# A change to a kernel

A Trainium2 kernel in raw Bass. Each change is traced through the code before it is run; then its result is given, and at the end why.

## The inputs

The reference program's inputs, by name, type and shape:

~~~text
x: float32 [8, 512, 256]
ctx_1024: float32 [8, 64, 256]
condB_tau: float32 [8]
fside_BxS2_0: float32 [8, 64]
condB_pt: float32 [8]
_lenS2: int32 [8]
L0_xcond_Wq: float32 [256, 256]
L0_xcond_bq: float32 [256]
L0_xcond_Wk: float32 [256, 256]
L0_xcond_bk: float32 [256]
L0_xcond_Wv: float32 [256, 256]
L0_xcond_bv: float32 [256]
L0_xcond_Wo: float32 [256, 256]
L0_xcond_bo: float32 [256]
L0_ffn_gate_w: float32 [256, 8]
L0_ffn_w1: float32 [8, 256, 512]
L0_ffn_b1: float32 [8, 512]
L0_ffn_ln1_g: float32 [8, 512]
L0_ffn_ln1_b: float32 [8, 512]
L0_ffn_w2: float32 [8, 512, 256]
L0_ffn_b2: float32 [8, 256]
L0_ffn_ln_g: float32 [256]
L0_ffn_ln_b: float32 [256]
L1_xcond_Wq: float32 [256, 256]
L1_xcond_bq: float32 [256]
L1_xcond_Wk: float32 [256, 256]
L1_xcond_bk: float32 [256]
L1_xcond_Wv: float32 [256, 256]
L1_xcond_bv: float32 [256]
L1_xcond_Wo: float32 [256, 256]
L1_xcond_bo: float32 [256]
L1_ffn_W1: float32 [256, 1024]
L1_ffn_b1: float32 [1024]
L1_ffn_quantum_phases: float32 [1024]
L1_ffn_quantum_weights_real: float32 [1024]
L1_ffn_quantum_weights_imag: float32 [1024]
L1_ffn_W2: float32 [1024, 256]
L1_ffn_b2: float32 [256]
L2_xcond_W_a: float32 [256, 256]
L2_xcond_W_c: float32 [256, 512]
L2_ffn_router_w: float32 [8, 256]
L2_ffn_w1: float32 [8, 1024, 256]
L2_ffn_b1: float32 [8, 1024]
L2_ffn_w2: float32 [8, 256, 1024]
L2_ffn_b2: float32 [8, 256]
L3_xcond_Wq: float32 [256, 256]
L3_xcond_bq: float32 [256]
L3_xcond_Wk: float32 [256, 256]
L3_xcond_bk: float32 [256]
L3_xcond_Wv: float32 [256, 256]
L3_xcond_bv: float32 [256]
L3_xcond_Wo: float32 [256, 256]
L3_xcond_bo: float32 [256]
L3_ffn_w_gate: float32 [1024, 256]
L3_ffn_w_up: float32 [1024, 256]
L3_ffn_w_down: float32 [256, 1024]
~~~

## The kernel

This version passes the check below. Parts that the changes do not touch are left out, as marked.

~~~python
from contextlib import ExitStack
import numpy as np
import concourse.bass as bass
from concourse import mybir
F32 = mybir.dt.float32
BF16 = mybir.dt.bfloat16
I32 = mybir.dt.int32
U32 = mybir.dt.uint32
ALU = mybir.AluOpType
ACT = mybir.ActivationFunctionType
AX = mybir.AxisListType
P = 128
NB, SEQ, D = 8, 512, 256
TPB = SEQ // P
NT = NB * TPB
DC = D // P
S = 64
H, DK = 16, 16
HPC = H // DC
GROUPS, GP = 2, P // 2
HPG = GP // DK
GW = HPG * S
DSPLIT = 3
VW = DK + 1
E, TOPK = 8, 2
F0, F1, F2, F3 = 512, 1024, 1024, 1024
NTILES = TOPK * NT + E
CAP = (NT + 1) * P
EPS = 1e-5
MAGIC = 1.5 * 2.0 ** 23
TWO_PI = 2.0 * np.pi
WINDOW, DEV_POW = 16.0, 128.0
C_ID, C_TRI, C_ONE = 0, P, 2 * P
C_HM = 3 * P
C_SPLIT = C_HM + HPG
# ... lines 36 to 57 left out
def wait_pos(eng, sem, value):
    if not (isinstance(value, int) and value <= 0):
        eng.wait_ge(sem, value)
def over_batches(eng, step, count=NB):
# ... lines 62 to 73 left out
def is_first(b):
    return isinstance(b, int) and b == 0
class Core:
    def __init__(self, nc, ctx, a):
        self.nc, self.a = nc, a
        self.stale = []
        sem = lambda n: ctx.enter_context(nc.semaphore(n))
        self.zeroed, self.padded = sem("zeroed"), sem("padded")
        self.scattered = [sem(f"scattered{s}") for s in range(2)]
        self.g_in = [sem(f"g_in{r}") for r in range(RING)]
# ... lines 84 to 86 left out
        sb = lambda n, s, d=F32: ctx.enter_context(nc.sbuf_tensor(n, s, d))
        self.x = sb("x_res", [P, NT * D])
        self.cst = sb("cst", [P, C_N])
        self.stats = sb("stats", [P, NT, 6])
        self.mean = sb("mean", [P, NT])
        self.rstd = sb("rstd", [P, NT])
        self.half = sb("half", [P, NT])
        self.lnt = sb("lnt", [P, 3, NT])
# ... lines 95 to 100 stand in the diff
        self.wt = [sb(f"wt{j}", [P, NT]) for j in range(TOPK)]
# ... lines 102 to 108 stand in the diff
        return self.x[:, bass.ds(n * D, D)]
RING = 4
BANK = 512
def scoped(k):
    nc, taken = k.nc, [0]
    ctx = ExitStack()
    sb = lambda n, s, d=F32: ctx.enter_context(nc.sbuf_tensor(n, s, d))
    def ps(name, shape, dtype=F32):
# ... lines 117 to 124 left out
    def sem(name):
        handle = ctx.enter_context(nc.semaphore(name))
        k.stale.append(handle)
        return handle
    return ctx, sb, ps, sem
def clear_stale(k, pool, own):
# ... lines 131 to 137 left out
        numbers = numbers[n:]
def load_stage(nc, k):
# ... lines 140 to 224 stand in the diff
        self.taken, self.chain, self.var, self.done = (sem(name + n) for n in ("_st", "_ch", "_var", "_rstd"))
    def statistics(self, dve, n, at=None):
        at = self.k.xt(n) if at is None else at
        dve.bn_stats(self.k.stats[:, bass.ds(n, 1), :], at).then_inc(self.taken, 1)
    def moments(self, dve, b):
        k, ch = self.k, self.chain
        tiles = bass.ds(b * TPB, TPB)
        me, ve, mo, vo = (k.stats[:, tiles, j] for j in (1, 2, 4, 5))
        d, m2, v = (k.lnt[:, j, tiles] for j in range(3))
        mean = k.mean[:, tiles]
        dve.wait_ge(self.taken, (b + 1) * TPB)
        dve.tensor_tensor(d, me, mo, ALU.subtract).then_inc(ch, 1)
        dve.tensor_tensor(m2, ve, vo, ALU.add).then_inc(ch, 1)
        dve.tensor_tensor(mean, me, mo, ALU.add).then_inc(ch, 1)
# ... lines 239 to 241 left out
        dve.tensor_scalar(m2, m2, 1.0 / D, EPS, ALU.mult, ALU.add).then_inc(ch, 1)
        dve.wait_ge(ch, 5 * b + 5)
        dve.tensor_tensor(v, v, m2, ALU.add).then_inc(self.var, 1)
    def root(self, pool, b):
        k, tiles = self.k, bass.ds(b * TPB, TPB)
# ... lines 247 to 253 stand in the diff
        self.before = 32 * (NT // RING) * k.gathers
# ... lines 255 to 260 stand in the diff
            wait_pos(pool, self.whole, n - RING + 1)
            for j in range(TOPK):
                pool.indirect_dma_start(
                    out=self.got[j][t][:, :], out_offset=None, in_=self.k.ys[:, :],
                    in_offset=bass.IndirectOffsetOnAxis(ap=self.k.pos[j][:, n:n + 1], axis=0)
                ).then_inc(self.k.g_in[t], 16)
    def add(self, dve, b):
# ... lines 268 to 290 stand in the diff
            dve.wait_ge(self.whole, n + 1)
            self.norm.statistics(dve, n)
        self.norm.moments(dve, b)
ATT_LOADS = 8
def load_attention(eng, k, L):
    for c in "qkvo":
        eng.dma_start(k.att_w[c][:, :, :], k.a[f"L{L}_xcond_W{c}"]).then_inc(k.att_in, 16)
    for c, t in zip("qkvo", k.att_b):
        src = k.a[f"L{L}_xcond_b{c}"]
        eng.dma_start(t[:, :], src if c in "qk" else src.partition_broadcast(P)).then_inc(k.att_in, 16)
def attention(nc, k, L):
    ctx, sb, ps, sem = scoped(k)
    a = k.a
    nm = f"a{L}_"
    W = DC * GW
    SLOTS = HPC // 2
# ... lines 307 to 314 stand in the diff
        dl = [sb(f"{nm}dl{s}", [P, S], BF16) for s in range(2)]
        va = [sb(f"{nm}va{s}", [P, H // 2, 2, DK]) for s in range(2)]
# ... lines 317 to 322 left out
        sc_b = [ps(f"{nm}sc{c}", [P, W]) for c in range(2)]
        tr_b = [ps(f"{nm}tr{c}", [P, SLOTS, P]) for c in range(2)]
# ... lines 325 to 352 stand in the diff
                pool.wait_ge(va_zero, 3)
# ... lines 354 to 382 stand in the diff
                def turn(b, c):
                    if c == 0:
                        pe.wait_ge(z_done, b + 1)
                        pe.wait_ge(k_done, b + 1)
                        pe.wait_ge(v_done, b + 1)
                    else:
                        pe.wait_ge(drained, DRAINS * b + 1)
                    for i in range(TPB):
                        mm = pe.transpose(pr_b[:, i * P:(i + 1) * P], z[:, i, c * P:(c + 1) * P], k.ident)
                    mm.then_inc(filled, 1)
                def queries(b, c):
                    pe.wait_ge(drained, DRAINS * b + 2 + c)
                    for kk in range(DC):
# ... lines 396 to 411 stand in the diff
                    groups = [slice(g * GP, (g + 1) * GP) for g in range(GROUPS)]
                    for rows, bank in zip(groups, sc_b):
# ... lines 414 to 437 left out
                def project(n, pairs, t):
                    pe.wait_ge(o_norm, pairs)
                    wait_pos(pe, x_added, n)
                    for c in range(DC):
# ... lines 442 to 463 stand in the diff
                            for i in range(SLOTS):
                                at = (g * SLOTS + i) * P
                                mm = pe.transpose(tr_b[g][:, i, :], pr[t % 2][:, at:at + P], k.ident)
# ... lines 467 to 551 stand in the diff
                            pr_b[:, None, c * S:(c + 1) * S].to_broadcast([P, HPG, S]), bk[:, c:c + 1],
                            k.cst[:, C_HM:C_HM + HPG, None].to_broadcast([P, HPG, S]), ALU.add, ALU.mult)
                    v.then_inc(k_done, 1)
                def drain_values(b, s):
                    dve.wait_ge(filled, FILLS * b + KV)
                    wait_pos(dve, o_ps, 2 * (b - 1))
                    for j in range(2):
# ... lines 559 to 565 stand in the diff
                    wide = [bank[:, :].rearrange("p (h l) -> p h l", h=HPC) for bank in sc_b]
# ... lines 567 to 569 left out
                    for g in range(GROUPS):
                        dve.wait_ge(s_max, 2 * n + g + 1)
                        dve.tensor_tensor(pr[t % 2][:, g * W:(g + 1) * W].rearrange("p (h l) -> p h l", h=HPC), wide[g],
                                          mx[g][:, :, None].to_broadcast([P, HPC, S]),
                                          ALU.subtract).then_inc(s_sub, 1)
                def scale(pair, u):
# ... lines 576 to 578 left out
                def residual(n):
                    dve.wait_ge(y_ps, n + 1)
# ... lines 581 to 624 stand in the diff
                out_norm.moments(dve, NB - 1)
def dispatch(nc, k, L):
    ctx, sb, ps, sem = scoped(k)
    nm = f"r{L}_"
    with ctx:
# ... lines 630 to 638 left out
        lgt, eq, cand, rest, place, prod = (t3(n) for n in ("lgt", "eq", "cand", "rest", "place", "prod"))
# ... lines 640 to 642 left out
        shift, moved = sb(nm + "shift", [P, E]), sb(nm + "moved", [P, NT, E])
        chosen, before = ([t3(f"{n}{s}") for s in range(2)] for n in ("chosen", "before"))
# ... lines 645 to 651 stand in the diff
        bank = [ps(f"{nm}b{s}", [P, DC, SEQ]) for s in range(2)]
# ... lines 653 to 661 stand in the diff
        code_e = bc(k.cst[:, None, C_E:C_E + E])
        region = bc(k.cst[:, None, C_REGION:C_REGION + E])
        with nc.Block() as block:
            @block.sync
            def _(sp):
                sp.dma_start(gate[:, :, :], k.a[f"L{L}_gate"]).then_inc(w_in, 16)
                k.late(sp)
            @block.tensor
            def _(pe):
                def turn(b, s):
                    pe.wait_ge(z_done, b + 1)
# ... lines 673 to 717 left out
            def _(dve):
# ... lines 719 to 726 left out
                def then(n, op):
                    op.then_inc(v, 1)
                    dve.wait_ge(v, n + 1)
                    return n + 1
# ... lines 731 to 820 left out
                dve.wait_ge(gap_exp, 1)
# ... lines 822 to 829 left out
                n = then(n, dve.reciprocal(k.wt[0][:, :], den[:, :]))
# ... lines 831 to 837 stand in the diff
                    for t in range(TPB):
                        n = b * TPB + t
                        for j in range(TOPK):
# ... lines 841 to 852 stand in the diff
ROUTE_STEPS = 21
# ... lines 854 to 871 left out
def experts(nc, k, L):
    ctx, sb, ps, sem = scoped(k)
    a = k.a
    nm = f"e{L}_"
    F = F0 if L == 0 else F2
    FC = F // P
    norm = L == 0
# ... lines 879 to 900 left out
        y_b = ps(nm + "py", [P, 512])
        c_in = sem(nm + "c_in")
        x_in = [sem(f"{nm}x_in{s}") for s in range(2)]
# ... lines 904 to 921 left out
                def step(j, s, first, more):
                    wait_pos(sp, xT_ps, j - 1)
                    row = sp.value_load(k.rows[0:1, bass.ds(j, 1)], min_val=0, max_val=E * CAP)
                    sp.dma_start(xin[s][:, :], k.xs[bass.ds(row, P), :]).then_inc(x_in[s], 16)
# ... lines 926 to 1011 left out
                def centre(j, s):
                    dve.wait_ge(rsq, j + 1)
                    dve.tensor_scalar(h[s][:, :], h[s][:, :], mv[s][:, 0:1], rs[s][:, :],
                                      ALU.subtract, ALU.mult).then_inc(h_ready, 1)
# ... lines 1016 to 1034 left out
                    def root(j, s):
                        pool.wait_ge(var, j + 1)
                        pool.tensor_tensor(rs[s][:, :], ve[s][:, :], k.half[:, 0:1], ALU.pow).then_inc(rsq, 1)
# ... lines 1038 to 1046 left out
def experts_gelu(nc, k):
    ctx, sb, ps, sem = scoped(k)
    a = k.a
    nm = "e2_"
    F, FC = F2, F2 // P
# ... lines 1052 to 1064 left out
        x_in = [sem(f"{nm}x_in{s}") for s in range(2)]
# ... lines 1066 to 1076 left out
                def step(j, s, first, more):
                    wait_pos(sp, xT_ps, j - 1)
                    row = sp.value_load(k.rows[0:1, bass.ds(j, 1)], min_val=0, max_val=E * CAP)
                    sp.dma_start(xin[s][:, :], k.xs[bass.ds(row, P), :]).then_inc(x_in[s], 16)
# ... lines 1081 to 1169 left out
    ctx, sb, ps, sem = scoped(k)
    nm = "c2_"
    with ctx:
        got = [[sb(f"{nm}g{j}_{r}", [P, D]) for r in range(RING)] for j in range(TOPK)]
        before = 32 * (NT // RING) * k.gathers
        k.gathers += 1
        part, whole = sem(nm + "part"), sem(nm + "whole")
# ... lines 1177 to 1201 left out
    ctx, sb, ps, sem = scoped(k)
    nm = "c0_"
    with ctx:
        g = sb(nm + "g", [P, D])
        got = [[sb(f"{nm}g{j}_{r}", [P, D]) for r in range(RING)] for j in range(TOPK)]
        before = 32 * (NT // RING) * k.gathers
        k.gathers += 1
        w_in, scaled, part, whole, u_done, m_done, x_done = (sem(nm + c) for c in ("w_in", "scaled", "part", "whole", "u", "m", "x"))
# ... lines 1210 to 1213 left out
            def _(sp):
                sp.dma_start(g[:, :], k.a["L0_ffn_ln_g"].partition_broadcast(P)).then_inc(w_in, 16)
# ... lines 1216 to 1243 left out
            def _(act):
                with act.Fori(0, NB) as b:
                    for t in range(TPB):
                        act.wait_ge(k.g_in[t], b * 32 + (32 + before))
                        act.activation(got[0][t][:, :], got[0][t][:, :], ACT.Copy,
                                       scale=k.wt[0][:, bass.ds(b * TPB + t, 1)]).then_inc(scaled, 1)
# ... lines 1250 to 1285 left out
    ctx, sb, ps, sem = scoped(k)
# ... lines 1287 to 1296 left out
        k.arriving = L == 2 and k.next_att is not None
# ... lines 1298 to 1314 left out
def quantum_ffn(nc, k):
    ctx, sb, ps, sem = scoped(k)
    nm = "f1_"
    a = k.a
    HS = 4
    FC = F1 // P
# ... lines 1321 to 1331 left out
        norm = Norm(k, sem, nm + "out")
        w_in, v, sc = k.f1_in, sem(nm + "v"), sem(nm + "sc")
        z_done, b_done, zT_ps, zT_copied, h_ps, u_done, near_done, frac, sine, mixed, q_done, y_ps, x_added = (
            sem(nm + n) for n in ("z", "b", "zT_ps", "zT_copied", "h_ps", "u", "near", "frac", "sine",
                                  "mixed", "q", "y_ps", "x"))
# ... lines 1337 to 1340 left out
                def bias(b):
                    pool.wait_ge(z_done, b + 1)
                    xs = k.x[:, bass.ds(b * (TPB * D), TPB * D)].rearrange("p (t d) -> p t d", t=TPB)
                    pool.tensor_tensor(xs, xs, b2[:, None, :].to_broadcast([P, TPB, D]), ALU.add).then_inc(b_done, 1)
# ... lines 1345 to 1355 left out
                def then(op):
                    n[0] += 1
                    op.then_inc(v, 1)
                    dve.wait_ge(v, n[0])
# ... lines 1360 to 1419 left out
                def statistics(b, t):
                    m = b * TPB + t
                    dve.wait_ge(x_added, m + 1)
                    norm.statistics(dve, m)
# ... lines 1424 to 1470 left out
                def step(b, s, after):
                    if after(1):
                        hidden(b + 1, lambda f: copy(b + 2, s) if f == 6 and after(2) else None)
# ... lines 1474 to 1520 left out
    ctx, sb, ps, sem = scoped(k)
    nm = "a2_"
# ... lines 1523 to 1528 left out
        cx = [sb(f"{nm}cx{s}", [P, DC, 2, S]) for s in range(2)]
# ... lines 1530 to 1540 left out
        norm = Norm(k, sem, nm + "out")
        w_in, v, ga = k.win_in, sem(nm + "v"), sem(nm + "ga")
        cx_in = [sem(f"{nm}cx_in{s}") for s in range(2)]
# ... lines 1544 to 1550 left out
            def _(sp):
                def step(b, s, first, last):
                    wait_pos(sp, c_ps, b - 1)
                    for j in range(2):
                        sp.dma_start(cx[s][:, :, j, :],
                                     a["ctxT"][bass.ds(b, 1)].rearrange("b p c l -> p (b c) l")).then_inc(cx_in[s], 16)
                over_batches(sp, step)
# ... lines 1558 to 1560 left out
                def then(op):
                    n[0] += 1
                    op.then_inc(v, 1)
                    dve.wait_ge(v, n[0])
# ... lines 1565 to 1613 left out
                def statistics(b):
                    dve.wait_ge(x_added, b + 1)
                    for t in range(TPB):
                        norm.statistics(dve, b * TPB + t)
                    norm.moments(dve, b)
# ... lines 1619 to 1633 left out
            def _(pool):
                with pool.Fori(0, NB) as b:
                    norm.root(pool, b)
# ... lines 1637 to 1714 left out
def ternary_ffn(nc, k, out):
    ctx, sb, ps, sem = scoped(k)
    nm = "f3_"
    a = k.a
    FC = F3 // P
    with ctx:
# ... lines 1721 to 1753 left out
                    def then(op):
                        n[0] += 1
                        op.then_inc(v, 1)
                        dve.wait_ge(v, n[0])
# ... lines 1758 to 1772 left out
                def _(pe):
                    pe.wait_ge(v, 3)
                    pe.matmul(tb[:, 0:3], k.cst[:, C_ONE:C_ONE + P], wsum[:, :], start=True, stop=True).then_inc(tot_ps, 1)
# ... lines 1776 to 1778 left out
        with nc.Block() as block:
# ... lines 1780 to 1906 left out
            def _(sp):
                def step(b, s, first, last):
                    sp.wait_ge(x_added, b * TPB + TPB)
                    xs = k.x[:, bass.ds(b * (TPB * D), TPB * D)].rearrange("p (t d) -> p t d", t=TPB)
                    sp.dma_start(out[bass.ds(b, 1)].rearrange("b (t p) d -> p (b t) d", p=P), xs).then_inc(stored, 16)
# ... lines 1912 to 1916 left out
        def _(sp):
            load(sp, k)
def store_stage(nc, k, out):
    ctx, sb, ps, sem = scoped(k)
# ... lines 1921 to 1924 left out
            def _(sp):
                for b in range(NB):
                    sp.dma_start(out[b].rearrange("(t p) d -> p t d", p=P),
                                 k.x[:, b * TPB * D:(b + 1) * TPB * D].rearrange("p (t d) -> p t d", t=TPB)
                                 ).then_inc(stored, 16)
                sp.wait_ge(stored, 16 * NB)
def build(nc, a, out, stages="a0 m0 a1 f1 w2 m2 a3 f3"):
    nothing = lambda sp: None
    with ExitStack() as ctx:
# ... lines 1934 to 1950 stand in the diff
                after = [L for L in layers if L > int(st[1])]
# ... lines 1952 to 2059 left out
~~~

## The check

Each version is built for the chip and then run in the instruction-level simulator with its race detector on. The run must end, and the outputs must be finite and agree with the reference within bounds. A version can fail by a data race, a semaphore race, a deadlock, NaN or inf, wrong values, a read of memory that it has not written, or a refusal by the build. The simulator fills memory that was never written with NaN and refuses most reads of bytes that still belong to an earlier tile.

## Change 1, to the kernel above

~~~diff
--- before.py
+++ after.py
@@ -95,6 +95,8 @@
         self.tau = sb("tau", [P, NB])
         self.delta = sb("delta", [P, NB * S], BF16)
         self.ones = sb("ones", [P, P], BF16)
+        self.zero = sb("zero", [P, D])
+        self.x_in, self.small_in = [sem(f"x_in{b}") for b in range(NB)], sem("small_in")
         self.xs = nc.dram_tensor("sorted_in", [E * CAP + P, D], F32, kind="Internal").ap()
         self.ys = nc.dram_tensor("sorted_out", [NTILES * P, D], F32, kind="Internal").ap()
         self.pos = [sb(f"pos{j}", [P, NT], U32) for j in range(TOPK)]
@@ -102,7 +104,7 @@
         self.att_w = {c: sb("att_w" + c, [P, DC, D]) for c in "qkvo"}
         self.att_b = [sb("att_b" + c, [P, DC if c in "qk" else D]) for c in "qkvo"]
         self.att_in, self.att_loads = sem("att_in"), 0
-        self.arriving = self.normed = False
+        self.arriving, self.loading = False, True
         self.f1_in, self.win_in, self.f3_in = sem("f1_in"), sem("win_in"), sem("f3_in")
         self.ident = self.cst[:, C_ID:C_ID + P]
     def xt(self, n):
@@ -140,85 +142,30 @@
     ctx, sb, ps, sem = scoped(k)
     a = k.a
     with ctx:
-        loaded, x_loaded, half_set = sem("ld_small"), sem("ld_x"), sem("ld_half")
-        zero_set = sem("ld_zero_set")
-        zero = sb("ld_zero", [P, D])
-        rest = sb("ld_rest", [P, NB * S])
-        part = [sb(f"ld_part{j}", [P, NB * S], BF16) for j in range(DSPLIT)]
-        ones_set, split = sem("ld_ones"), sem("ld_split")
+        zero_set, ones_set = sem("ld_zero_set"), sem("ld_ones")
         with nc.Block() as block:
             @block.sync
             def _(sp):
                 for b in range(NB):
                     sp.dma_start(k.x[:, b * TPB * D:(b + 1) * TPB * D].rearrange("p (t d) -> p t d", t=TPB),
-                                 a["x"][b].rearrange("(t p) d -> p t d", p=P)).then_inc(x_loaded, 16)
+                                 a["x"][b].rearrange("(t p) d -> p t d", p=P)).then_inc(k.x_in[b], 16)
             @block.scalar
             def _(act):
-                act.dma_start(k.cst[:, :], a["cst"]).then_inc(loaded, 16)
-                act.dma_start(k.tau[:, :], a["tau"].partition_broadcast(P)).then_inc(loaded, 16)
-                act.dma_start(rest[:, :], a["delta"].partition_broadcast(P)).then_inc(loaded, 16)
-                if k.first_att is not None:
-                    load_attention(act, k, k.first_att)
+                act.dma_start(k.cst[:, :], a["cst"]).then_inc(k.small_in, 16)
+                load_attention(act, k, k.first_att)
+                act.dma_start(k.tau[:, :], a["tau"].partition_broadcast(P)).then_inc(k.small_in, 16)
             @block.gpsimd
             def _(pool):
-                pool.memset(k.half[:, :], -0.5).then_inc(half_set, 1)
+                pool.memset(k.half[:, :], -0.5).then_inc(zero_set, 1)
                 pool.memset(k.ones[:, :], 1.0).then_inc(ones_set, 1)
-                pool.memset(zero[:, :], 0.0).then_inc(zero_set, 1)
-                pool.wait_ge(zero_set, 1)
-                pool.dma_start(k.xs[E * CAP:E * CAP + P, :], zero[:, :]).then_inc(k.zeroed, 16)
-                pool.wait_ge(k.zeroed, 16)
-            @block.vector
-            def _(dve):
-                dve.wait_ge(loaded, 48)
-                dve.tensor_scalar(k.tau[:, :], k.tau[:, :], DK ** -0.5, None, ALU.mult)
-                def then(n, op):
-                    op.then_inc(split, 1)
-                    dve.wait_ge(split, n)
-                then(1, dve.tensor_scalar(rest[:, :], rest[:, :], DK ** -0.5, None, ALU.mult))
-                then(2, dve.tensor_copy(part[0][:, :], rest[:, :]))
-                then(3, dve.tensor_tensor(rest[:, :], rest[:, :], part[0][:, :], ALU.subtract))
-                then(4, dve.tensor_copy(part[1][:, :], rest[:, :]))
-                then(5, dve.tensor_tensor(rest[:, :], rest[:, :], part[1][:, :], ALU.subtract))
-                then(6, dve.tensor_copy(part[2][:, :], rest[:, :]))
-                then(7, dve.tensor_scalar(k.delta[:, :], part[0][:, :], k.cst[:, C_SPLIT:C_SPLIT + 1], None, ALU.mult))
-                for j in range(1, DSPLIT):
-                    then(7 + j, dve.scalar_tensor_tensor(k.delta[:, :], part[j][:, :],
-                                                         k.cst[:, C_SPLIT + j:C_SPLIT + j + 1], k.delta[:, :],
-                                                         ALU.mult, ALU.add))
-                for b in range(NB):
-                    if b == 0:
-                        dve.wait_ge(x_loaded, 16 * NB)
-                    for t in range(TPB):
-                        n = b * TPB + t
-                        dve.bn_stats(k.stats[:, n, :], k.x[:, n * D:(n + 1) * D])
+                pool.memset(k.zero[:, :], 0.0).then_inc(zero_set, 1)
+                pool.wait_ge(zero_set, 2)
+                pool.dma_start(k.xs[E * CAP:E * CAP + P, :], k.zero[:, :]).then_inc(k.zeroed, 16)
 def clean_stage(nc, k):
     with nc.Block() as block:
         @block.gpsimd
         def _(pool):
             clear_stale(k, pool, ())
-def ln_scalars(nc, k, name):
-    ctx, sb, ps, sem = scoped(k)
-    with ctx:
-        dv, pw = sem(name + "_lnv"), sem(name + "_lnp")
-        me, ve, mo, vo = (k.stats[:, :, j] for j in (1, 2, 4, 5))
-        d, m2, v = (k.lnt[:, j, :] for j in range(3))
-        with nc.Block() as block:
-            @block.vector
-            def _(dve):
-                dve.tensor_tensor(d, me, mo, ALU.subtract).then_inc(dv, 1)
-                dve.tensor_tensor(m2, ve, vo, ALU.add).then_inc(dv, 1)
-                dve.tensor_tensor(k.mean[:, :], me, mo, ALU.add).then_inc(dv, 1)
-                dve.wait_ge(dv, 3)
-                dve.scalar_tensor_tensor(v, d, 0.25, d, ALU.mult, ALU.mult).then_inc(dv, 1)
-                dve.tensor_scalar(k.mean[:, :], k.mean[:, :], 0.5, None, ALU.mult)
-                dve.tensor_scalar(m2, m2, 1.0 / D, EPS, ALU.mult, ALU.add).then_inc(dv, 1)
-                dve.wait_ge(dv, 5)
-                dve.tensor_tensor(v, v, m2, ALU.add).then_inc(pw, 1)
-            @block.gpsimd
-            def _(pool):
-                clear_stale(k, pool, (dv, pw))
-                pool.wait_ge(pw, 1)
-                pool.tensor_tensor(k.rstd[:, :], v, k.half[:, :], ALU.pow)
 class Norm:
     def __init__(self, k, sem, name):
         self.k = k
@@ -247,7 +194,6 @@
         pool.wait_ge(self.var, b + 1)
         pool.tensor_tensor(k.rstd[:, tiles], k.lnt[:, 2, tiles], k.half[:, tiles], ALU.pow).then_inc(self.done, 1)
 class Arrival:
-    EARLY = 2
     def __init__(self, k, sb, sem, nm):
         self.k = k
         self.got = [[sb(f"{nm}g{j}_{r}", [P, D]) for r in range(RING)] for j in range(TOPK)]
@@ -255,6 +201,8 @@
         self.scaled, self.part, self.whole = (sem(nm + c) for c in ("scaled", "part", "whole"))
         self.norm = Norm(k, sem, nm + "in")
         k.gathers += 1
+    def landed(self, eng, n):
+        eng.wait_ge(self.k.g_in[n % RING], n // TPB * 32 + (32 + self.before))
     def fetch(self, pool, b):
         for t in range(TPB):
             n = b * TPB + t
@@ -268,23 +216,27 @@
         k = self.k
         for t in range(TPB):
             n = b * TPB + t
-            dve.wait_ge(k.g_in[t], b * 32 + (32 + self.before))
+            self.landed(dve, n)
             for j, added in enumerate((self.part, self.whole)):
                 dve.scalar_tensor_tensor(k.xt(n), self.got[j][t][:, :], k.wt[j][:, n:n + 1], k.xt(n),
                                          ALU.mult, ALU.add).then_inc(added, 1)
                 dve.wait_ge(added, n + 1)
-    def add_later(self, pool, b):
+    def scale_first(self, act, n):
+        k, got = self.k, self.got[0][n % RING]
+        self.landed(act, n)
+        act.activation(got[:, :], got[:, :], ACT.Copy, scale=k.wt[0][:, n:n + 1]).then_inc(self.scaled, 1)
+    def add_first(self, pool, b):
         k = self.k
         for t in range(TPB):
             n = b * TPB + t
-            pool.wait_ge(k.g_in[t], b * 32 + (32 + self.before))
-            for j in range(TOPK):
-                got = self.got[j][t][:, :]
-                pool.tensor_scalar(got, got, k.wt[j][:, n:n + 1], None, ALU.mult).then_inc(self.scaled, 1)
-            for j, added in enumerate((self.part, self.whole)):
-                pool.wait_ge(self.scaled, TOPK * (n - self.EARLY * TPB) + j + 1)
-                pool.tensor_tensor(k.xt(n), k.xt(n), self.got[j][t][:, :], ALU.add).then_inc(added, 1)
-                pool.wait_ge(added, n + 1)
+            pool.wait_ge(self.scaled, n - 2 * TPB + 1)
+            pool.tensor_tensor(k.xt(n), k.xt(n), self.got[0][t][:, :], ALU.add).then_inc(self.part, 1)
+    def add_second(self, dve, n):
+        k = self.k
+        self.landed(dve, n)
+        dve.wait_ge(self.part, n + 1)
+        dve.scalar_tensor_tensor(k.xt(n), self.got[1][n % RING][:, :], k.wt[1][:, n:n + 1], k.xt(n),
+                                 ALU.mult, ALU.add).then_inc(self.whole, 1)
     def statistics(self, dve, b):
         for t in range(TPB):
             n = b * TPB + t
@@ -307,8 +259,9 @@
     with ctx:
         w, (bq, bk, bv, bo) = k.att_w, k.att_b
         bqt = sb(nm + "bqt", [P, DC, NB])
-        cx = [sb(f"{nm}cx{s}", [P, DC, 2, S]) for s in range(2)]
+        cx = sb(nm + "cx", [P, NB, DC, S])
         z = sb(nm + "z", [P, TPB, D])
+        shift = sb(nm + "shift", [P, NT])
         zT = sb(nm + "zT", [P, DC, SEQ])
         qT = [sb(f"{nm}qT{s}", [P, DC, SEQ]) for s in range(2)]
         kb = [sb(f"{nm}kb{s}", [P, DC * GW]) for s in range(2)]
@@ -325,28 +278,38 @@
         val_b, sum_b = ps(nm + "val", [P, DC * 2 * P]), ps(nm + "sum", [P, DC * 2 * P])
         out_b, pr_b = ps(nm + "out", [P, 512]), ps(nm + "pr", [P, 512])
         k.att_loads += ATT_LOADS
-        cx_in = [sem(f"{nm}cx_in{s}") for s in range(2)]
+        cx_in = [sem(f"{nm}cx_in{b}") for b in range(NB)]
         va_zero, va_init, bq_done = sem(nm + "va_zero"), sem(nm + "va_init"), sem(nm + "bq_done")
-        z_done, xb_done = sem(nm + "z_done"), sem(nm + "xb_done")
+        centred, z_done, xb_done = sem(nm + "centred"), sem(nm + "z_done"), sem(nm + "xb_done")
         filled, drained, k_done, v_done = (sem(nm + c) for c in ("filled", "drained", "k_done", "v_done"))
         s_ps, s_max, s_sub = (sem(nm + c) for c in ("s_ps", "s_max", "s_sub"))
         t_ps, t_evac, o_ps, o_ln, o_rec, o_norm = (
             sem(nm + c) for c in ("t_ps", "t_evac", "o_ps", "o_ln", "o_rec", "o_norm"))
         y_ps, x_added = sem(nm + "y_ps"), sem(nm + "x_added")
+        split = sem(nm + "split")
+        loading, k.loading = k.loading, False
         arrival = Arrival(k, sb, sem, nm + "ar_") if k.arriving else None
         k.arriving = False
+        in_norm = arrival.norm if arrival else Norm(k, sem, nm + "in") if loading else None
         out_norm = Norm(k, sem, nm + "out")
+        if loading:
+            rest = sb(nm + "rest", [P, NB * S])
+            part = [sb(f"{nm}part{j}", [P, NB * S], BF16) for j in range(DSPLIT)]
         FILLS, KV, ZT, Q = 5, 1, 2, 4
         DRAINS = 4
+        def load_context(eng):
+            for b in range(NB):
+                eng.dma_start(cx[:, b, :, :], a["ctxT"][b]).then_inc(cx_in[b], 16)
         with nc.Block() as block:
             @block.sync
             def _(sp):
-                for b in range(NB):
-                    wait_pos(sp, filled, FILLS * (b - 2) + KV)
-                    for j in range(2):
-                        sp.dma_start(cx[b % 2][:, :, j, :], a["ctxT"][b]).then_inc(cx_in[b % 2], 16)
+                if not loading:
+                    load_context(sp)
+                k.ahead(sp)
             @block.gpsimd
             def _(pool):
+                if loading:
+                    load_context(pool)
                 for s in range(2):
                     pool.memset(va[s][:, :, :, :], 0.0).then_inc(va_zero, 1)
                 pool.memset(of[:, :, :], 0.0).then_inc(va_zero, 1)
@@ -354,29 +317,25 @@
                 for j in range(2):
                     pool.memset(of[j * S:(j + 1) * S, j, :], 1.0).then_inc(va_init, 1)
                 pool.wait_ge(va_init, 2)
+                if arrival:
+                    arrival.fetch(pool, 0)
+                if in_norm:
+                    in_norm.root(pool, 0)
+                if arrival:
+                    arrival.fetch(pool, 1)
                 pool.wait_ge(k.att_in, 16 * k.att_loads)
-                def bias(b):
+                for b in range(NB):
+                    if in_norm and b + 1 < NB:
+                        in_norm.root(pool, b + 1)
                     pool.wait_ge(z_done, b + 1)
-                    xs = k.x[:, bass.ds(b * (TPB * D), TPB * D)].rearrange("p (t d) -> p t d", t=TPB)
+                    xs = k.x[:, b * (TPB * D):(b + 1) * (TPB * D)].rearrange("p (t d) -> p t d", t=TPB)
                     pool.tensor_tensor(xs, xs, bo[:, None, :].to_broadcast([P, TPB, D]), ALU.add).then_inc(xb_done, 1)
-                if arrival:
-                    for b in range(2):
-                        arrival.fetch(pool, b)
-                        arrival.norm.root(pool, b)
-                    for b in range(NB):
-                        bias(b)
-                        if b + 2 < NB:
-                            arrival.fetch(pool, b + 2)
-                        if b > 0:
-                            out_norm.root(pool, b - 1)
-                        if b + 2 < NB:
-                            arrival.add_later(pool, b + 2)
-                            arrival.norm.root(pool, b + 2)
-                else:
-                    bias(0)
-                    with pool.Fori(1, NB) as b:
-                        bias(b)
+                    if arrival and b + 2 < NB:
+                        arrival.fetch(pool, b + 2)
+                    if b > 0:
                         out_norm.root(pool, b - 1)
+                    if arrival and b + 2 < NB:
+                        arrival.add_first(pool, b + 2)
                 out_norm.root(pool, NB - 1)
             @block.tensor
             def _(pe):
@@ -396,16 +355,18 @@
                         mm = pe.matmul(pr_b[:, :], w["q"][:, kk, c * P:(c + 1) * P], zT[:, kk, :],
                                        start=(kk == 0), stop=(kk == DC - 1))
                     mm.then_inc(filled, 1)
-                def keys_values(b, s):
-                    pe.wait_ge(cx_in[s], 16 * b + (16 if s else 32))
+                def keys_values(b):
+                    pe.wait_ge(cx_in[b], 16)
                     wait_pos(pe, drained, DRAINS * b)
                     for c in range(DC):
                         for kk in range(DC):
                             pe.matmul(pr_b[:, c * S:(c + 1) * S], w["k"][:, kk, c * P:(c + 1) * P],
-                                      cx[s][:, kk, 0, :], start=(kk == 0), stop=(kk == DC - 1))
+                                      cx[:, b, kk, :], start=(kk == 0), stop=(kk == DC - 1))
                     for kk in range(DC):
-                        mm = pe.matmul(pr_b[:, P:P + D], cx[s][:, kk, :, :].rearrange("p j l -> p (j l)"),
-                                       w["v"][:, kk, :], start=(kk == 0), stop=(kk == DC - 1))
+                        for j in range(2):
+                            mm = pe.matmul(pr_b[j * S:(j + 1) * S, P:2 * P], cx[:, b, kk, :],
+                                           w["v"][:, kk, :].rearrange("p (c j e) -> p c j e", c=H // 2, j=2)[:, :, j, :],
+                                           start=(kk == 0), stop=(kk == DC - 1))
                     mm.then_inc(filled, 1)
                 def scores(n, s, t):
                     wait_pos(pe, s_sub, 2 * n)
@@ -442,22 +403,21 @@
                         mm = pe.matmul(out_b[:, 0:D], oT[t // 2][:, c, t % 2, :], w["o"][:, c, :],
                                        start=(c == 0), stop=(c == DC - 1))
                     mm.then_inc(y_ps, 1)
-                def step(b, s, after):
-                    first = is_first(b)
+                def step(b, s):
                     for t in range(TPB):
                         n = b * TPB + t
                         if t < TPB - 1:
                             scores(n + 1, s, t + 1)
-                        elif after(1):
+                        elif b + 1 < NB:
                             pe.wait_ge(drained, DRAINS * b + 2 * DRAINS)
                             pe.wait_ge(k_done, b + 2)
                             scores(n + 1, 1 - s, 0)
-                        if t == 1 and after(1):
+                        if t == 1 and b + 1 < NB:
                             turn(b + 1, 1)
-                        if t == 2 and after(1):
+                        if t == 2 and b + 1 < NB:
                             queries(b + 1, 1)
-                        if t == 3 and after(2):
-                            keys_values(b + 2, s)
+                        if t == 3 and b + 2 < NB:
+                            keys_values(b + 2)
                         for g in range(GROUPS):
                             pe.wait_ge(s_sub, 2 * n + g + 1)
                             wait_pos(pe, t_evac, 2 * n + g - 1)
@@ -467,85 +427,115 @@
                             mm.then_inc(t_ps, 1)
                         if t == 3:
                             project(n - 3, 2 * b + 1, 0)
-                        elif not first:
+                        elif b > 0:
                             project(n - 3, 2 * b - (1 if t == 0 else 0), t + 1)
-                        if t == 0 and after(1):
+                        if t == 0 and b + 1 < NB:
                             turn(b + 1, 0)
-                        if t == 1 and after(1):
+                        if t == 1 and b + 1 < NB:
                             queries(b + 1, 0)
                         if t % 2:
                             pe.wait_ge(t_evac, 2 * n + 2)
                             values(b, s, t // 2)
                 pe.wait_ge(k.att_in, 16 * k.att_loads)
                 pe.wait_ge(va_init, 2)
-                keys_values(0, 0)
+                if loading:
+                    pe.wait_ge(k.small_in, 32)
+                keys_values(0)
                 for c in range(DC):
                     turn(0, c)
                 for c in range(DC):
                     queries(0, c)
-                keys_values(1, 1)
+                keys_values(1)
                 pe.wait_ge(drained, DRAINS)
                 pe.wait_ge(k_done, 1)
                 scores(0, 0, 0)
-                over_batches_ahead(pe, step)
+                for b in range(NB):
+                    step(b, b % 2)
                 for t in range(1, TPB):
                     project(NT - TPB + t, 2 * NB if t > 1 else 2 * NB - 1, t)
             @block.scalar
             def _(act):
+                def normalise(b):
+                    act.wait_ge(centred, b + 1)
+                    wait_pos(act, filled, FILLS * (b - 1) + ZT + 1)
+                    for t in range(TPB):
+                        n = b * TPB + t
+                        o = act.activation(z[:, t, :], k.xt(n), ACT.Identity, bias=shift[:, n:n + 1],
+                                           scale=k.rstd[:, n:n + 1])
+                    o.then_inc(z_done, 1)
                 def drain_turn(b, c):
                     act.wait_ge(filled, FILLS * b + ZT + c)
                     act.activation(zT[:, c, :], pr_b[:, :], ACT.Copy).then_inc(drained, 1)
+                def delta_rows(b, s):
+                    act.activation(dl[s][:, :], k.delta[:, b * S:(b + 1) * S], ACT.Copy)
                 def drain_queries(b, s, c):
                     act.wait_ge(filled, FILLS * b + Q + c)
-                    act.activation(qT[s][:, c, :], pr_b[:, :], ACT.Identity, bias=bqt[:, c, bass.ds(b, 1)],
-                                   scale=k.tau[:, bass.ds(b, 1)]).then_inc(drained, 1)
+                    act.activation(qT[s][:, c, :], pr_b[:, :], ACT.Identity, bias=bqt[:, c, b:b + 1],
+                                   scale=k.tau[:, b:b + 1]).then_inc(drained, 1)
                 def reciprocals(pair):
                     act.wait_ge(o_ps, pair + 1)
                     act.activation(rec[:, :], sum_b[:, :], ACT.Ln).then_inc(o_ln, 1)
                     act.wait_ge(o_ln, pair + 1)
                     act.activation(rec[:, :], rec[:, :], ACT.Exp, scale=-1.0).then_inc(o_rec, 1)
-                def step(b, s, after):
+                def step(b, s):
+                    more = b + 1 < NB
                     for t in range(TPB):
                         n = b * TPB + t
-                        if t == 0 and not is_first(b):
-                            reciprocals(2 * b - 1)
-                        if t == 1 and after(1):
+                        if t == 0 and more:
+                            normalise(b + 1)
+                        if t == 1 and more:
                             drain_turn(b + 1, 1)
                         if t == 2:
                             reciprocals(2 * b)
-                            if after(1):
+                            if more:
+                                delta_rows(b + 1, 1 - s)
                                 drain_queries(b + 1, 1 - s, 1)
                         for g in range(GROUPS):
                             act.wait_ge(t_ps, 2 * n + g + 1)
                             act.activation(pT[t // 2][:, g * SLOTS:(g + 1) * SLOTS, t % 2, :], tr_b[g][:, :, :],
                                            ACT.Exp).then_inc(t_evac, 1)
-                        if t == 0 and after(1):
-                            drain_turn(b + 1, 0)
-                        if t == 1 and after(1):
+                        if t == 0:
+                            if b > 0:
+                                reciprocals(2 * b - 1)
+                            if more:
+                                drain_turn(b + 1, 0)
+                        if t == 1 and more:
                             drain_queries(b + 1, 1 - s, 0)
+                        if arrival and b + 2 < NB:
+                            arrival.scale_first(act, n + 2 * TPB)
+                if loading:
+                    act.dma_start(rest[:, :], a["delta"].partition_broadcast(P)).then_inc(k.small_in, 16)
                 act.preload_act_table_set("natural_log_exp_and_others")
+                normalise(0)
                 for c in range(DC):
                     drain_turn(0, c)
-                k.ahead(act)
-                act.wait_ge(bq_done, 1)
+                act.wait_ge(bq_done, 2 if loading else 1)
+                if loading:
+                    act.wait_ge(split, 7 + DSPLIT - 1)
+                delta_rows(0, 0)
                 for c in range(DC):
                     drain_queries(0, 0, c)
-                over_batches_ahead(act, step)
+                for b in range(NB):
+                    step(b, b % 2)
                 reciprocals(2 * NB - 1)
             @block.vector
             def _(dve):
-                def normalise(b):
+                def centre(b):
+                    if in_norm:
+                        dve.wait_ge(in_norm.done, b + 1)
+                    tiles = slice(b * TPB, (b + 1) * TPB)
+                    dve.scalar_tensor_tensor(shift[:, tiles], k.mean[:, tiles], -1.0, k.rstd[:, tiles],
+                                             ALU.mult, ALU.mult).then_inc(centred, 1)
+                def statistics(b):
+                    if loading:
+                        dve.wait_ge(k.x_in[b], 16)
+                        for t in range(TPB):
+                            in_norm.statistics(dve, b * TPB + t)
+                        in_norm.moments(dve, b)
                     if arrival:
-                        dve.wait_ge(arrival.norm.done, b + 1)
-                    wait_pos(dve, filled, FILLS * (b - 1) + ZT + 1)
-                    for t in range(TPB):
-                        n = b * TPB + t
-                        v = dve.tensor_scalar(z[:, t, :], k.xt(n), k.mean[:, bass.ds(n, 1)],
-                                              k.rstd[:, bass.ds(n, 1)], ALU.subtract, ALU.mult)
-                    v.then_inc(z_done, 1)
+                        arrival.statistics(dve, b)
                 def drain_keys(b, s):
                     dve.wait_ge(filled, FILLS * b + KV)
-                    dve.tensor_copy(dl[s][:, :], k.delta[:, bass.ds(b * S, S)])
                     for c in range(DC):
                         v = dve.scalar_tensor_tensor(
                             kb[s][:, c * GW:(c + 1) * GW].rearrange("p (h l) -> p h l", h=HPG),
@@ -559,7 +549,7 @@
                         h = slice(j * S, (j + 1) * S)
                         v = dve.tensor_tensor(
                             va[s][h, :, j, :],
-                            pr_b[h, P:P + D].rearrange("p (c j e) -> p c j e", c=H // 2, j=2)[:, :, j, :],
+                            pr_b[h, P:2 * P].rearrange("p (c e) -> p c e", c=H // 2),
                             bv[h, :].rearrange("p (c j e) -> p c j e", c=H // 2, j=2)[:, :, j, :], ALU.add)
                     v.then_inc(v_done, 1)
                 def softmax(n, t):
@@ -581,44 +571,71 @@
                     dve.tensor_tensor(k.xt(n), out_b[:, 0:D], k.xt(n), ALU.add).then_inc(x_added, 1)
                     dve.wait_ge(x_added, n + 1)
                     out_norm.statistics(dve, n)
-                def step(b, s, after):
-                    first = is_first(b)
+                def split_delta():
+                    def then(n, op):
+                        op.then_inc(split, 1)
+                        dve.wait_ge(split, n)
+                    then(1, dve.tensor_scalar(rest[:, :], rest[:, :], DK ** -0.5, None, ALU.mult))
+                    then(2, dve.tensor_copy(part[0][:, :], rest[:, :]))
+                    then(3, dve.tensor_tensor(rest[:, :], rest[:, :], part[0][:, :], ALU.subtract))
+                    then(4, dve.tensor_copy(part[1][:, :], rest[:, :]))
+                    then(5, dve.tensor_tensor(rest[:, :], rest[:, :], part[1][:, :], ALU.subtract))
+                    then(6, dve.tensor_copy(part[2][:, :], rest[:, :]))
+                    then(7, dve.tensor_scalar(k.delta[:, :], part[0][:, :], k.cst[:, C_SPLIT:C_SPLIT + 1], None, ALU.mult))
+                    for j in range(1, DSPLIT):
+                        then(7 + j, dve.scalar_tensor_tensor(k.delta[:, :], part[j][:, :],
+                                                             k.cst[:, C_SPLIT + j:C_SPLIT + j + 1], k.delta[:, :],
+                                                             ALU.mult, ALU.add))
+                def step(b, s):
+                    more = b + 1 < NB
                     for t in range(TPB):
                         n = b * TPB + t
-                        if t == 0 and after(1):
+                        if t == 0 and more:
+                            centre(b + 1)
                             drain_values(b + 1, 1 - s)
-                            normalise(b + 1)
-                        if t < TPB - 1 or after(1):
+                        if t < TPB - 1 or more:
                             softmax(n + 1, t + 1)
-                        if t == 0 and not first:
+                        if t == 0 and b > 0:
                             scale(2 * b - 1, 1)
                         if t == 2:
                             scale(2 * b, 0)
-                        if t == 3 and after(2):
+                        if t == 3 and b + 2 < NB:
                             drain_keys(b + 2, s)
                         if t == 3:
                             dve.wait_ge(xb_done, b + 1)
-                        if t == 3 or not first:
+                        if t == 3 or b > 0:
                             residual(n - 3)
-                        if t == 2 and not first:
+                        if arrival and b + 2 < NB:
+                            arrival.add_second(dve, n + 2 * TPB)
+                        if t == 2 and b > 0:
                             out_norm.moments(dve, b - 1)
-                        if arrival and t == TPB - 1 and after(2):
-                            arrival.statistics(dve, b + 2)
+                        if t == 3 and b + 2 < NB:
+                            statistics(b + 2)
+                if loading:
+                    statistics(0)
+                    dve.wait_ge(k.small_in, 48)
+                    dve.tensor_scalar(k.tau[:, :], k.tau[:, :], DK ** -0.5, None, ALU.mult).then_inc(bq_done, 1)
+                    dve.wait_ge(bq_done, 1)
                 dve.wait_ge(k.att_in, 16 * k.att_loads)
                 for c in range(DC):
                     v = dve.tensor_scalar(bqt[:, c, :], k.tau[:, :], bq[:, c:c + 1], None, ALU.mult)
                 v.then_inc(bq_done, 1)
                 dve.wait_ge(va_zero, 2)
                 if arrival:
-                    for b in range(2):
-                        arrival.add(dve, b)
-                        arrival.statistics(dve, b)
-                normalise(0)
+                    arrival.add(dve, 0)
+                    arrival.statistics(dve, 0)
+                centre(0)
                 drain_keys(0, 0)
                 drain_values(0, 0)
+                if loading:
+                    split_delta()
                 drain_keys(1, 1)
+                if arrival:
+                    arrival.add(dve, 1)
+                statistics(1)
                 softmax(0, 0)
-                over_batches_ahead(dve, step)
+                for b in range(NB):
+                    step(b, b % 2)
                 scale(2 * NB - 1, 1)
                 for t in range(1, TPB):
                     residual(NT - TPB + t)
@@ -645,7 +662,7 @@
         code = t2("code")
         top = [sb(f"{nm}top{j}", [P, NT]) for j in range(TOPK)]
         gap, den = sb(nm + "gap", [P, NT]), sb(nm + "den", [P, NT])
-        pad, zero = sb(nm + "pad", [P, E], U32), sb(nm + "zero", [P, D])
+        pad = sb(nm + "pad", [P, E], U32)
         cnt = [sb(f"{nm}cnt{j}", [P, E]) for j in range(4)]
         base = sb(nm + "base", [1, E])
         tile2 = sb(nm + "tiles", [1, NTILES])
@@ -653,9 +670,9 @@
         lg = [ps(f"{nm}lg{s}", [P, 512]) for s in range(2)]
         pp = [ps(f"{nm}pp{s}", [P, 512]) for s in range(2)]
         (w_in, z_done, zT_ps, zT_copied, lg_ps, lg_read, v, chosen_done, place_ps, pos_done, gap_done, gap_exp,
-         cnt_ps, pad_done, zero_set, z_kept) = (
+         cnt_ps, pad_done, z_kept) = (
             sem(nm + c) for c in ("w_in", "z_done", "zT_ps", "zT_copied", "lg_ps", "lg_read", "v", "chosen",
-                                  "place_ps", "pos", "gap", "gap_exp", "cnt_ps", "pad", "zero_set", "z_kept"))
+                                  "place_ps", "pos", "gap", "gap_exp", "cnt_ps", "pad", "z_kept"))
         sent = 16 * NT * k.mixtures
         padded = 16 * E * k.mixtures
         bc = lambda t: t.to_broadcast([P, TPB, E])
@@ -831,7 +848,7 @@
                 n = then(n, dve.tensor_tensor(k.wt[1][:, :], k.wt[1][:, :], k.wt[0][:, :], ALU.mult))
             @block.gpsimd
             def _(pool):
-                pool.memset(zero[:, :], 0.0).then_inc(zero_set, 1)
+                pool.wait_ge(k.zeroed, 16)
                 for b in range(NB):
                     pool.wait_ge(pos_done, b + 1)
                     pool.wait_ge(z_kept, b + 1)
@@ -841,12 +858,11 @@
                             pool.indirect_dma_start(
                                 out=k.xs[:, :], out_offset=bass.IndirectOffsetOnAxis(ap=sent_to[j][:, n:n + 1], axis=0),
                                 in_=zk[b % len(zk)][:, t * D:(t + 1) * D], in_offset=None).then_inc(k.scattered[b % 2], 16)
-                pool.wait_ge(zero_set, 1)
                 pool.wait_ge(pad_done, 1)
                 for e in range(E):
                     pool.indirect_dma_start(
                         out=k.xs[:, :], out_offset=bass.IndirectOffsetOnAxis(ap=pad[:, e:e + 1], axis=0),
-                        in_=zero[:, :], in_offset=None).then_inc(k.padded, 16)
+                        in_=k.zero[:, :], in_offset=None).then_inc(k.padded, 16)
                 for s in range(2):
                     pool.wait_ge(k.scattered[s], sent + 16 * NT)
                 pool.wait_ge(k.padded, padded + 16 * E)
@@ -1934,17 +1950,14 @@
         k = Core(nc, ctx, a)
         todo = stages.split()
         layers = [int(st[1]) for st in todo if st[0] == "a"]
-        k.first_att = layers[0] if layers else None
+        k.first_att = layers[0]
         load_stage(nc, k)
         weights = ExitStack()
         room = lambda n, words: weights.enter_context(nc.sbuf_tensor(n, [P, words], F32))
         def run(st, ahead=nothing):
             k.ahead = ahead
-            if k.normed or k.arriving:
+            if not k.loading:
                 clean_stage(nc, k)
-            else:
-                ln_scalars(nc, k, st)
-            k.normed = st != "m2"
             if st[0] == "a":
                 attention(nc, k, int(st[1]))
             elif st[0] == "m":
~~~

### Trace

**1. Diff, in order.**
- Core: adds `zero`, `x_in[0..7]`, `small_in`, and `loading`.
- `load_stage`: per-batch x semaphores. cst and tau go on `small_in`. The delta split, the first statistics and the `zeroed` wait leave.
- `ln_scalars` is removed.
- Arrival: `landed`, `scale_first` (Act), `add_first` (Pool), `add_second` (DVE) replace `add_later`; semaphores `scaled`, `part`, `whole`.
- Attention buffers: `cx` holds all 8 batches; adds `shift`, `rest`, `part`; adds `centred`, `split`, `in_norm`.
- SP/Pool: context loads, `k.ahead(sp)`, new Pool order.
- PE: value matmuls go to two 64-partition halves of `pr_b`, columns 128 to 255.
- Act: takes `normalise` and `delta_rows`.
- DVE: `centre`, `statistics`, `split_delta`, `add_second`.
- `dispatch`: uses `k.zero` and waits `k.zeroed`.
- `build`: no clean stage before the first attention.

**2. Zero rows.** `pool.wait_ge(zero_set, 2)` covers both counted memsets before the DMA reads `k.zero`. The completion wait moves to `pool.wait_ge(k.zeroed, 16)` at the head of dispatch's Pool stream, before its scatters. The padding DMAs read the same persistent buffer. This closes.

**3. Stale semaphores.** Could the first attention inherit `ld_zero_set` at 2? The removed `ln_scalars` allocated `dv` after `loaded` had reached 48 and excluded `dv` from its own clear. Its wait at 3 worked in the passing version, so freed numbers were not handed straight back there. The allocator and lines 131 to 137 are left out. The printed evidence shows no failure.

**4. `small_in`.** Act issues cst (+16) and tau (+16) in the load stage, then delta (+16) in attention with no wait between. PE has `pe.wait_ge(k.small_in, 32)`. Can a third transfer help meet 32? The Trainium skill's DMA page says that DMAs in flight on one semaphore can fill an earlier transfer's count. So 32 may come from cst and delta, or from parts of all three. Is the data exposed? The first transpose using `k.ident` waits `z_done` ≥ 1. That follows `centred`, and DVE reaches `centre(0)` only after `dve.wait_ge(k.small_in, 48)`. The bytes are therefore protected, but the wait itself is ambiguous. It remains a possible semaphore race.

**5. First normalisation, loading.** DVE `statistics(0)` waits `x_in[0]` at 16, takes four statistics, and `moments(0)` raises `var` to 1. Pool `root(0)` raises `done` to 1. DVE `centre(0)` writes `shift[:,0:4]`, and `centred` becomes 1. Act computes x·rstd − mean·rstd, which is correct. Pool's bias waits `z_done` ≥ 1 before overwriting x. For batch 1, Act's z write waits `filled` ≥ 3, which is `turn(0,1)`. For batch 7 it waits 33, which is `turn(6,1)`. The z slot is safe.

**6. Value matmuls.** The stationary operand is [128,64] and the moving one has 8·16 = 128 columns. Outputs start at partitions 0 and 64. Do the start flags clear each other? For kk=0, j=0 clears quadrants 0 and 1 and j=1 clears quadrants 2 and 3. For kk=1 both accumulate with their bits intact. The PSUM page makes zero regions quadrant-wide, so this is sound. The drain reads [64,8,16] for each half and matches the `va` slice. Whether the builder accepts a 2-D output beside a 3-D moving operand is not printed.

**7. `delta_rows`.** `dl[s]` is written on Act before `drain_queries(b,s,1)`. PE scores of batch b+1 wait `drained` ≥ 4b+8, which includes that later Act increment. The overwritten slot's readers are batch b−1 scores, and Act has passed `o_ps` ≥ 2b+1 beforehand. Batch 0 waits `split` ≥ 9, matching steps 1 to 9. These orders hold.

**8. Arrival, opening.** This path applies after m2, in a3. Pool runs `fetch(0)`, `root(0)`, `fetch(1)`. DVE `add(0)` brings `part` and `whole` to 4, and statistics raise `var` to 1. Pool's root lets `centre(0)` go. `fetch(1)` waits `whole` at 2 to 5 minus one, that is n−3 = 1 to 4 for n = 4 to 7, which is satisfied. DVE `add(1)` brings `part` to 8 and `statistics(1)` brings `var` to 2.

**9. Pool trip b=0.** `root(1)` is satisfied and the bias follows `z_done` 1. `fetch(2)` needs `whole` 5 to 8, available. No output root occurs since b is 0. `add_first(2)` waits `scaled` 1 to 4, from Act's step 0 `scale_first` on tiles 8 to 11. Act can progress because PE and DVE step 0 progress. `part` reaches 12, and DVE's four `add_second` calls wait `part` 9 to 12. Step 0 completes.

**10. Pool trip b=1.** Is Pool's order compatible with DVE's? The order is:
- `in_norm.root(pool, 2)`, supplied by `statistics(2)` at DVE step 0, t=3.
- bias(1), then `fetch(3)`.
- `out_norm.root(pool, b - 1)`, that is root(0), which waits `out_norm.var` ≥ 1.
- only then `arrival.add_first(pool, 3)`, which raises `part` from 12 to 13 and on.

**11. DVE step b=1.** At t=0, n=4. After `residual(1)` comes `arrival.add_second(dve, n + 2 * TPB)`, tile 12. Inside it is `dve.wait_ge(self.part, n + 1)`, a wait for 13. The sole source of `out_norm.var` 1 is `if t == 2 and b > 0: out_norm.moments(dve, b - 1)`, later in this same stream. It cannot move forward, since `residual(3)` at t=2 supplies its last statistic.

So DVE at t=0 needs Pool's `add_first(3)`. Pool stands before it in `out_norm.root(0)`, needing DVE's t=2. Does any other producer raise `part`? `add` ran only for batches 0 and 1 (8 increments) and `add_first(2)` gave 4. The total is 12, one short. The cycle closes on every schedule.

**12. Did the removed order have it?** The old Pool also placed the output root before `add_later`, but DVE first waited on the arrival at t=3 in `arrival.statistics`, after `moments(0)` at t=2. Moving the second addition onto DVE at t=0 creates the cycle.

**13. Remaining places.** `k.ahead(sp)` has an unseen body. `scaled` at n−7 for n=8 is 1, which agrees with Act's first increment. `bq_done` 2 agrees with the tau scaling plus bqt.

**14. Weighing.** The certain fault is the Pool/DVE cycle in a3, with `part` held at 12 against 13 and `out_norm.var` at 0 against 1. The `small_in` wait at 32 comes earlier in the run but depends on increments mixing, and its data is protected by the wait at 48. Ranking the certain fault first, the forecast is that the run hangs.

Verdict before the run: it deadlocks (chance of passing: 3 in 100).

### Result

The version failed with a semaphore race.

~~~text
SemaphoreRace: PE (I-183) waits for semaphore $117 small_in >= 32, which can be met by Activation (I-71) (incremented it to 32) and also by Activation (I-1451) (incremented it to 48): on hardware the wait may pass after either.
~~~

## Trying a fix

Step 4 found this: PE I-183 waits $117 `small_in` at 32, while the delta load, likely I-1451, raises it to 48 unordered. The repair waits for all three transfers, 48. Step 10's separate cycle is cured by placing `add_first` before `out_norm.root`.

~~~diff
--- before.py
+++ after.py
@@ -333,8 +333,8 @@
                     if arrival and b + 2 < NB:
                         arrival.fetch(pool, b + 2)
+                    if arrival and b + 2 < NB:
+                        arrival.add_first(pool, b + 2)
                     if b > 0:
                         out_norm.root(pool, b - 1)
-                    if arrival and b + 2 < NB:
-                        arrival.add_first(pool, b + 2)
                 out_norm.root(pool, NB - 1)
             @block.tensor
@@ -440,5 +440,5 @@
                 pe.wait_ge(va_init, 2)
                 if loading:
-                    pe.wait_ge(k.small_in, 32)
+                    pe.wait_ge(k.small_in, 48)
                 keys_values(0)
                 for c in range(DC):
~~~

No increment lies beyond 48, and Act issues all three transfers without waiting for PE. In a3, `add_first` now needs only Act's scaling within the same step, so DVE can reach the moments at t=2 that `out_norm.root` needs. No semaphore or buffer is added. The remaining risks are reused load-stage semaphores, the early `k.ahead(sp)` and the unseen part of the builder; they lower the chance moderately. Chance of passing: 66 in 100.

The patched version stopped with an error in the simulator.

~~~text
RuntimeError: Attempt to update semaphore #131 a2_x but it's being used by a software dma
~~~

### A second try, on top of the first

The first try's cause held: the `small_in` race is gone, and the run reaches a later stage, where another fault shows. The message is about number 131, now `a2_x`, which is still held by a software DMA. Of the printed Pool DMAs, those counting `k.zeroed`, `k.scattered`, `k.padded` and `k.g_in` use semaphores that Core keeps. The change added one exception: with `loading` true, `load_context(pool)` counts on the eight `cx_in` semaphores, which come from `sem` of `scoped` and are freed with the attention stage. Number 131 is likely one of them, handed on to a stage that raises it from an engine. A repair can keep Pool DMAs off scoped semaphores. Act can issue these loads by hardware DGE, still apart from SP's x loads, and without eight more lasting semaphores.

~~~diff
--- before.py
+++ after.py
@@ -309,6 +309,4 @@
             @block.gpsimd
             def _(pool):
-                if loading:
-                    load_context(pool)
                 for s in range(2):
                     pool.memset(va[s][:, :, :, :], 0.0).then_inc(va_zero, 1)
@@ -505,4 +503,5 @@
                             arrival.scale_first(act, n + 2 * TPB)
                 if loading:
+                    load_context(act)
                     act.dma_start(rest[:, :], a["delta"].partition_broadcast(P)).then_inc(k.small_in, 16)
                 act.preload_act_table_set("natural_log_exp_and_others")
~~~

Act's queue is hardware DGE, and the load stage of the passing version already counted Act's loads on a scoped semaphore. Each `cx_in[b]` still gets one increment of 16, which PE awaits, and Act issues the loads before any wait of its own. No semaphore or buffer is added. The open risk is a later stage that the run has not clearly reached, above all a3 with its reordered Pool stream; the traced orders there close. Chance of passing: 77 in 100.

The patched version passed the check.

The pass bears out the last try's cause, though that number 131 was once a `cx_in` semaphore rests on unseen allocation. The patch cures the fault and was not run on a chip. It gives up Pool issuing the first context loads. Delta is now issued behind eight of them, and PE and DVE wait for it at 48, although PE's `keys_values(0)` does not read it. The `add_first` swap was never run alone.

## Why change 1 failed

The deciding rule comes from the first message: an increment that a wait does not count but that can help meet it must be ordered after that wait or after the increments that it counts, whether or not the data is protected. Act's delta load is ordered after neither PE's wait at 32 nor the landing of cst and tau. In the kernel before the change, the only printed wait on the shared semaphore was for all three loads, `dve.wait_ge(loaded, 48)`.

The second message gives another rule: a semaphore may not be updated by an engine while it is still held by a software DMA. Before the change the printed Pool DMAs counted on Core's lasting semaphores, and SP issued the context loads.

On a chip the printed reads would survive this race. PE's first use of `k.ident` follows `z_done`, which follows `centred`, and DVE reaches `centre(0)` only after `dve.wait_ge(k.small_in, 48)`, the full total.

The trace in hindsight. Step 4 described the race correctly but left it as "possible", and step 14 ranked it below the Pool/DVE cycle because the data was protected. The assumption not checked was that protected data softens a semaphore race. The race also lies in the first attention, whereas the cycle needs `arrival`, which step 8 places in a3.

The cycle in steps 10 and 11 recounts correctly, but no run showed it: the unpatched version failed before a3, and both patched versions have the swapped order. By the code it would hang a chip as well. The patched version does not have it: there `arrival.add_first(pool, b + 2)` precedes the output root.

The trace missed the second fault. Step 1 lists the context loads under SP and Pool without asking on which semaphores Pool counts them, and step 3 asks of reused numbers only whether an old value remains.

To carry over. When a change leaves a wait below the full total of its semaphore, check that each further increment is ordered after that wait or after the increments that it counts. If one that can help meet the wait is ordered after neither, forecast the semaphore race even where another wait protects the data, and rank it ahead of a hang in a later stage. When a change moves a DMA to Pool, check also that its semaphore is not freed for an engine to raise later.
